# A change to a kernel

A Trainium2 kernel in Tile for eight cores. Each change is traced through the code before it is run; then its result is given, and at the end why.

## The inputs

From the reference program:

~~~python
kernel_name = 'mk_recurrent_d1_jaxref_r8_216fce'
_drawn_inputs = setup_float32
def setup_float32(seed: int=0):
    np.random.seed(seed)
    _w = jnp.asarray
    def _L0_attn_setup():
        import jax, jax.numpy as jnp
        import numpy as np
        B, T, C, H = (2, 256, 256, 16)
        HD = C // H
        BASE = 10000.0
        def _rope_tables(seq_len, d):
            p = jnp.arange(d // 2, dtype=jnp.float32)
            theta = jnp.power(BASE, -2.0 ** p / d)
            pos = jnp.arange(1, seq_len + 1, dtype=jnp.float32)[:, None]
            c = pos * theta
            ang = jnp.concatenate([c, c], axis=-1)
            return (jnp.cos(ang), jnp.sin(ang))
        def _rope(x):
            d = x.shape[-1]
            cos, sin = _rope_tables(x.shape[-2], d)
            half = d // 2
            x_rot = jnp.concatenate([-x[..., half:], x[..., :half]], axis=-1)
            return x * cos + x_rot * sin
        key = jax.random.key(0)
        k1, k2, k3 = jax.random.split(key, 3)
        x = jax.random.normal(k1, (B, T, C), dtype=jnp.float32)
        Wqkv = jax.random.normal(k2, (3 * C, C), dtype=jnp.float32) * 0.02
        bqkv = jnp.zeros((3 * C,), dtype=jnp.float32)
        Wo = jax.random.normal(k3, (C, C), dtype=jnp.float32) * 0.02
        bo = jnp.zeros((C,), dtype=jnp.float32)
        return {'x': x, 'Wqkv': Wqkv, 'bqkv': bqkv, 'Wo': Wo, 'bo': bo}
    _L0_attn_in = _L0_attn_setup()
    def _L0_ffn_setup():
        import math
        import jax, jax.numpy as jnp
        import numpy as np
        DIM = 256
        RANK = 8
        B, T = (4, 512)
        def _orthogonal(key, n):
            a = jax.random.normal(key, (n, n), dtype=jnp.float32)
            q, r = jnp.linalg.qr(a)
            q = q * jnp.sign(jnp.diagonal(r))[None, :]
            return q
        key = jax.random.key(0)
        kx, kf = jax.random.split(key)
        x = jax.random.normal(kx, (B, T, DIM), dtype=jnp.float32)
        fkeys = jax.random.split(kf, RANK)
        factors = jnp.stack([_orthogonal(fkeys[r], DIM) * (r + 1) ** (-0.5) for r in range(RANK)])
        bias = jnp.zeros((DIM,), dtype=jnp.float32)
        return {'x': x, 'factors': factors, 'bias': bias}
    _L0_ffn_in = _L0_ffn_setup()
    _d = {'L0_attn_x': _L0_attn_in['x'], 'L0_attn_Wqkv': _L0_attn_in['Wqkv'], 'L0_attn_bqkv': _L0_attn_in['bqkv'], 'L0_attn_Wo': _L0_attn_in['Wo'], 'L0_attn_bo': _L0_attn_in['bo'], 'L0_ffn_factors': _L0_ffn_in['factors'], 'L0_ffn_bias': _L0_ffn_in['bias']}
    _x0 = _d['L0_attn_x']
    _d['L0_attn_x'] = jax.random.normal(jax.random.fold_in(jax.random.key(0), 1), (4, 512, 256), dtype=_x0.dtype)
    del _x0
    return _d
def setup_float32(seed=0):
    import zlib
    import numpy as np
    out = dict(_drawn_inputs(seed))
    spreads = {'L0_attn_bqkv': (0.0, 0.754), 'L0_attn_bo': (0.0, 0.397), 'L0_ffn_bias': (0.0, 0.8)}
    factors = {'L0_attn_Wqkv': 8.0, 'L0_attn_Wo': 4.974}
    for name, (base, spread) in spreads.items():
        noise = np.random.default_rng([zlib.crc32(name.encode()), seed]).standard_normal(out[name].shape)
        drawn = base * np.exp(spread * noise) if base else spread * noise
        out[name] = jnp.asarray(drawn.astype(out[name].dtype))
    for name, factor in factors.items():
        out[name] = (out[name] * factor).astype(out[name].dtype)
    return out
def setup_inputs():
    return {k: jnp.asarray(v).astype(jnp.bfloat16) for k, v in setup_float32(0).items()}
~~~

## The kernel

This version passes the check below.

~~~python
import numpy as np
import ml_dtypes
import concourse.bass as bass
import concourse.tile as tile
from concourse import mybir
F32 = mybir.dt.float32
BF = mybir.dt.bfloat16
F16 = mybir.dt.float16
AF = mybir.ActivationFunctionType
OP = mybir.AluOpType
PSUM = bass.MemoryType.PSUM
MROW = 22
def input_shard_spec():
    return {"L0_attn_x": (("core_a", "core_b"), None, None)}
def _consts():
    ident = np.eye(128)
    sel = np.zeros((128, 256))
    for h in range(8):
        base = (h // 4) * 128 + (h % 4) * 32
        for e in range(16):
            sel[h * 16 + e, base + e] = 1.0
        for d in range(8):
            sel[h * 16 + d + 8, base + 16 + d] = -1.0
            sel[h * 16 + d, base + 16 + d + 8] = 1.0
    dup = np.zeros((128, 128))
    for a in range(128):
        for b in range(128):
            if a // 32 == b // 32 and a % 16 == b % 16 and a % 32 != MROW and b % 32 != MROW:
                dup[a, b] = 0.25
    for j in range(8):
        sel[:, 32 * j + MROW] = 0.0
    id2 = np.zeros((128, 128))
    id2[:64, :64] = np.eye(64)
    id2[:64, 64:] = np.eye(64)
    main = np.concatenate([ident, sel, dup, id2], axis=1).astype(ml_dtypes.bfloat16)
    p = np.arange(8, dtype=np.float32)
    theta = np.power(np.float32(10000.0), (-(np.float32(2.0) ** p) / np.float32(16))).astype(np.float32)
    pos = np.arange(1, 513, dtype=np.float32)[:, None]
    c = (pos * theta).astype(np.float32)
    ang = np.concatenate([c, c], axis=-1).astype(np.float64)
    tab = np.zeros((128, 512))
    for j in range(4):
        tab[32 * j:32 * j + 16] = np.cos(ang).T
        tab[32 * j + 16:32 * j + 32] = np.sin(ang).T
        tab[32 * j + MROW] = 1.0
    tabk = tab.astype(np.float16)
    tabq = np.stack([tab[:, par::2] for par in range(2)]).astype(np.float16)
    mask = np.zeros((2, 128, 384))
    for par in range(2):
        q = np.arange(128)[:, None]
        mask[par, :, :256] = np.where(np.arange(256)[None, :] > 2 * q + par, -1.0e30, 0.0)
        mask[par, :, 256:] = np.where(np.arange(128)[None, :] > 2 * q + par, -1.0e30, 0.0)
    cv = np.zeros((128, 8), dtype=np.float32)
    cv[MROW::32, 4:] = -1.0
    return main, tabk, tabq, mask.astype(ml_dtypes.bfloat16), cv
def kernel(tc, ins, outs):
    nc = tc.nc
    x = ins["L0_attn_x"]
    wqkv, bqkv = ins["L0_attn_Wqkv"], ins["L0_attn_bqkv"]
    wo, bo = ins["L0_attn_Wo"], ins["L0_attn_bo"]
    fac, fb = ins["L0_ffn_factors"], ins["L0_ffn_bias"]
    out = outs[0]
    main_np, tabk_np, tabq_np, mask_np, cv_np = _consts()
    main_d = nc.inline_tensor(main_np, name="c_main")
    tabk_d = nc.inline_tensor(tabk_np, name="c_tabk")
    tabq_d = nc.inline_tensor(tabq_np, name="c_tabq")
    cv_d = nc.inline_tensor(cv_np, name="c_cv")
    mask_d = nc.inline_tensor(mask_np, name="c_mask")
    par_g = nc.gpsimd.partition_id() % 2
    par_t = nc.tensor.partition_id() % 2
    with tc.tile_pool(name="sb", bufs=1) as sb, \
            tc.tile_pool(name="mm", bufs=2, space=PSUM) as pmm, \
            tc.tile_pool(name="py", bufs=1, space=PSUM) as py, \
            tc.tile_pool(name="pms", bufs=2, space=PSUM) as pms:
        xr = sb.tile([128, 4, 256], BF, name="xr")
        xv = x.rearrange("one (t p) c -> p (one t) c", p=128)
        nc.scalar.dma_start(out=xr[:], in_=xv)
        cm = sb.tile([128, 640], BF, name="cm")
        cv = sb.tile([128, 8], F32, name="cv")
        nc.scalar.dma_start(out=cv[:], in_=cv_d[:, :])
        nc.sync.dma_start(out=cm[:], in_=main_d[:, :])
        wr = sb.tile([128, 6, 256], BF, name="wr")
        nc.sync.dma_start(out=wr[:], in_=wqkv.rearrange("(r p) c -> p r c", p=128))
        bcol = sb.tile([128, 6], BF, name="bcol")
        nc.scalar.dma_start(out=bcol[:], in_=bqkv.rearrange("(r p) -> p r", p=128), allow_slow_non_contiguous=True)
        tabk = sb.tile([128, 512], F16, name="tabk")
        nc.sync.dma_start(out=tabk[:], in_=tabk_d[:, :])
        tabq = sb.tile([128, 256], F16, name="tabq")
        nc.gpsimd.dma_start(out=tabq[:], in_=tabq_d[bass.ds(par_g, 1), :, :].rearrange("o p c -> p (o c)"))
        mask = sb.tile([128, 384], BF, name="mask")
        nc.gpsimd.dma_start(out=mask[:], in_=mask_d[bass.ds(par_g, 1), :, :].rearrange("o p c -> p (o c)"))
        xq = sb.tile([128, 2, 256], BF, name="xq")
        nc.gpsimd.dma_start(
            out=xq[:],
            in_=x.rearrange("one (t p two) c -> p (one t) two c", p=128, two=2)[:, :, bass.ds(par_g, 1), :].rearrange("p t o c -> p t (o c)"))
        wor = sb.tile([128, 2, 256], BF, name="wor")
        nc.sync.dma_start(out=wor[:], in_=wo.rearrange("(r p) c -> p r c", p=128))
        fr = sb.tile([128, 2, 8, 256], BF, name="fr")
        for cc in range(2):
            nc.sync.dma_start(out=fr[:, cc], in_=fac.rearrange("r (cc p) e -> cc p r e", p=128)[cc])
        fbr = sb.tile([1, 256], BF, name="fbr")
        nc.scalar.dma_start(out=fbr[:], in_=fb[:].unsqueeze(0))
        bor = sb.tile([1, 256], BF, name="bor")
        nc.scalar.dma_start(out=bor[:], in_=bo[:].unsqueeze(0))
        ident = cm[:, 0:128]
        sel = cm[:, 128:384]
        dup = cm[:, 384:512]
        id2 = cm[:, 512:640]
        ones = sb.tile([128, 128], BF, name="ones")
        nc.gpsimd.memset(ones[:], 1.0)
        zero = sb.tile([128, 272], BF, name="zero")
        nc.gpsimd.memset(zero[:], 0.0)
        p0 = sb.tile([128, 16, 256], BF, name="p0")
        p1 = sb.tile([128, 16, 512], BF, name="p1")
        nc.gpsimd.memset(p0[:, :, 0:64], 0.0)
        nc.gpsimd.memset(p1[:, :, 0:64], 0.0)
        vt = sb.tile([128, 4, 16, 17], BF, name="vt")
        nc.gpsimd.memset(vt[:, :, :, 16:17], 1.0)
        eps = sb.tile([128, 1], F32, name="eps")
        nc.vector.memset(eps[:], 1e-5)
        wqk = sb.tile([128, 2, 2, 512], BF, name="wqk")
        for which in range(2):
            ps = pmm.tile([128, 2, 512], F32, tag="mm", name="ps")
            for cc in range(2):
                for rb in range(2):
                    nc.tensor.matmul(ps[:, cc, rb * 256:(rb + 1) * 256],
                                     wr[:, which * 2 + rb, cc * 128:(cc + 1) * 128], sel,
                                     start=True, stop=True)
            for cc in range(2):
                if cc == 0:
                    nc.vector.tensor_copy(wqk[:, which, cc], ps[:, cc])
                else:
                    nc.scalar.copy(wqk[:, which, cc], ps[:, cc])
        wv = sb.tile([128, 2, 256], BF, name="wv")
        wot = sb.tile([128, 2, 256], BF, name="wot")
        ps = pms.tile([128, 2, 256], BF, tag="ms", name="ps")
        for cc in range(2):
            for rb in range(2):
                nc.tensor.transpose(ps[:, cc, rb * 128:(rb + 1) * 128], wr[:, 4 + rb, cc * 128:(cc + 1) * 128], ident)
        nc.scalar.copy(wv[:], ps[:])
        ps = pms.tile([128, 2, 256], BF, tag="ms", name="ps")
        for cc in range(2):
            for rb in range(2):
                nc.tensor.transpose(ps[:, cc, rb * 128:(rb + 1) * 128], wor[:, rb, cc * 128:(cc + 1) * 128], ident)
        nc.scalar.mul(wot[:], ps[:], 0.5)
        bps = pms.tile([128, 8], F32, tag="ms", name="bps")
        for rb in range(4):
            for gl in range(2):
                nc.tensor.matmul(bps[:, rb * 2 + gl:rb * 2 + gl + 1], sel[:, gl * 128:(gl + 1) * 128],
                                 bcol[:, rb:rb + 1], start=True, stop=True)
        bpos = sb.tile([128, 8], F32, name="bpos")
        nc.vector.tensor_tensor(bpos[:], bps[:], cv[:], OP.add)
        xn = sb.tile([128, 4, 256], BF, name="xn")
        st = sb.tile([128, 4, 6], F32, name="st")
        mv = sb.tile([128, 4, 2], F32, name="mv")
        rs = sb.tile([128, 4], F32, name="rs")
        for t in range(4):
            nc.vector.bn_stats(st[:, t], xr[:, t])
            nc.vector.bn_aggr(mv[:, t], st[:, t])
        nc.scalar.activation(rs[:], mv[:, :, 1], AF.Sqrt, bias=eps[:])
        nc.vector.reciprocal(rs[:], rs[:])
        for t in range(4):
            nc.vector.tensor_scalar(xn[:, t], xr[:, t], mv[:, t, 0:1], rs[:, t:t + 1], OP.subtract, OP.mult)
        nc.scalar.preload_act_table(AF.Exp)
        xnt = sb.tile([128, 2, 256, 2], BF, name="xnt")
        for cc in range(2):
            ps = pms.tile([128, 512], BF, tag="ms", name="ps")
            for t in range(4):
                nc.tensor.transpose(ps[:, t * 128:(t + 1) * 128], xn[:, t, cc * 128:(cc + 1) * 128], ident)
            nc.vector.tensor_copy(xnt[:, cc].rearrange("p a b -> p (a b)"), ps[:])
        qs = sb.tile([128, 4, 256], BF, name="qs")
        ks = sb.tile([128, 4, 512], BF, name="ks")
        qd = sb.tile([128, 4, 256], BF, name="qd")
        qps = pmm.tile([128, 4, 256], F32, tag="mm", name="qps")
        for g in range(4):
            for cc in range(2):
                nc.tensor.matmul(qps[:, g], wqk[:, 0, cc, g * 128:(g + 1) * 128],
                                 xnt[:, cc, :, bass.ds(par_t, 1)].rearrange("p a o -> p (a o)"),
                                 start=(cc == 0), stop=(cc == 1))
            nc.vector.scalar_tensor_tensor(qs[:, g], qps[:, g], bpos[:, g:g + 1], tabq[:], OP.add, OP.mult)
        qdp = pmm.tile([128, 4, 256], F32, tag="mm", name="qdp")
        for g in range(4):
            nc.tensor.matmul(qdp[:, g], dup, qs[:, g], start=True, stop=True)
        for g2 in range(2):
            nc.scalar.copy(qd[:, 2 * g2:2 * g2 + 2], qdp[:, 2 * g2:2 * g2 + 2])
        for g2 in range(2):
            kps = pmm.tile([128, 2, 512], F32, tag="mm", name="kps")
            for gl in range(2):
                g = 2 * g2 + gl
                for cc in range(2):
                    nc.tensor.matmul(kps[:, gl], wqk[:, 1, cc, g * 128:(g + 1) * 128],
                                     xnt[:, cc].rearrange("p a b -> p (a b)"),
                                     start=(cc == 0), stop=(cc == 1))
                nc.vector.scalar_tensor_tensor(ks[:, g], kps[:, gl], bpos[:, 4 + g:5 + g], tabk[:], OP.add, OP.mult)
        for kb in range(4):
            vps = pms.tile([128, 256], F32, tag="ms", name="vps")
            for cc in range(2):
                nc.tensor.matmul(vps[:], xnt[:, cc, kb * 64:(kb + 1) * 64, :].rearrange("p a b -> p (a b)"),
                                 wv[:, cc], start=(cc == 0), stop=(cc == 1))
            nc.scalar.copy(vt[:, kb, :, 0:16], vps[:].rearrange("p (h d) -> p h d", h=16))
        fsum = sb.tile([128, 2, 256], BF, name="fsum")
        fps = pms.tile([128, 2, 256], F32, tag="ms", name="fps")
        for r in range(8):
            nc.tensor.matmul(fps[:], ident, fr[:, :, r, :], start=(r == 0), stop=(r == 7))
        nc.vector.tensor_scalar(fsum[:], fps[:], float(1.0 / np.sqrt(8.0)), None, OP.mult)
        g2t = sb.tile([128, 2, 256], F32, name="g2t")
        th = sb.tile([128, 2, 256], F32, name="th")
        for t in range(2):
            hps = pms.tile([128, 256], F32, tag="ms", name="hps")
            for cc in range(2):
                nc.tensor.matmul(hps[:], xnt[:, cc, t * 128:(t + 1) * 128, bass.ds(par_t, 1)].rearrange("p a o -> p (a o)"),
                                 fsum[:, cc], start=(cc == 0), stop=False)
            nc.tensor.matmul(hps[:], ones[0:1, :], fbr[:], start=False, stop=True)
            nc.scalar.activation(th[:, t], hps[:], AF.Tanh, scale=0.5)
            nc.vector.scalar_tensor_tensor(g2t[:, t], th[:, t], 1.0, hps[:], OP.add, OP.mult)
        cps = pms.tile([128, 256], F32, tag="ms", name="cps")
        half = sb.tile([1, 128], BF, name="half")
        nc.vector.memset(half[:], 0.5)
        for cc in range(2):
            nc.tensor.matmul(cps[:], bcol[:, 4 + cc:5 + cc].to_broadcast([128, 128]), wot[:, cc], start=(cc == 0), stop=False)
        nc.tensor.matmul(cps[:], half[:], bor[:], start=False, stop=True)
        xg = sb.tile([128, 2, 256], F32, name="xg")
        for t in range(2):
            nc.vector.tensor_tensor(xg[:, t], g2t[:, t], cps[:], OP.mult)
            nc.vector.tensor_tensor(xg[:, t], xg[:, t], xq[:, t], OP.add)
        yps = [py.tile([128, 16, 17], F32, name=f"yps{t}") for t in range(2)]
        for t in range(2):
            nc.tensor.matmul(yps[t][:].rearrange("p h d -> p (h d)"), zero[:, 0:128], zero[:, 0:272], start=True, stop=True,
                             skip_group_check=True)
        def pv(t, h, blk, kb):
            src = p0 if t == 0 else p1
            nc.tensor.matmul(yps[t][:, h, :], src[:, h, blk * 128:(blk + 1) * 128], vt[:, kb, h, :],
                             start=False, stop=True, skip_group_check=True)
        o = sb.tile([128, 2, 256], BF, name="o")
        gat = [sb.tile([128, 8, 256], BF, name=f"gat{t}") for t in range(2)]
        ov = out.rearrange("b (t p two) c -> t two p b c", p=128, two=2)
        def finish(t):
            rl = sb.tile([128, 16], F32, name=f"rl{t}")
            nc.vector.reciprocal(rl[:], yps[t][:, :, 16])
            yb = sb.tile([128, 16, 16], BF, name=f"yb{t}")
            nc.vector.tensor_tensor(yb[:], yps[t][:, :, 0:16], rl[:].unsqueeze(2).to_broadcast([128, 16, 16]), OP.mult)
            ytp = pms.tile([128, 2, 128], BF, tag="ms", name="ytp")
            for cc in range(2):
                nc.tensor.transpose(ytp[:, cc], yb[:, cc * 8:(cc + 1) * 8, :].rearrange("p h d -> p (h d)"), ident)
            yt = sb.tile([128, 2, 128], BF, name=f"yt{t}")
            nc.vector.tensor_copy(yt[:], ytp[:])
            sps = pms.tile([128, 256], F32, tag="ms", name="sps")
            for cc in range(2):
                nc.tensor.matmul(sps[:], yt[:, cc], wot[:, cc], start=(cc == 0), stop=(cc == 1))
            tmp = sb.tile([128, 256], F32, name=f"tmp{t}")
            nc.vector.tensor_tensor(tmp[:], sps[:], g2t[:, t], OP.mult)
            nc.vector.tensor_tensor(o[:, t], tmp[:], xg[:, t], OP.add)
            with tc.collective(replica_groups=[list(range(8))], shared_outs=[gat[t][:]], sems=1) as cc_:
                (recv,) = cc_.sems
                inc = cc_.remote_dma_broadcast_einops(gat[t][:], o[:, t], remote_sem=recv, repeat="R p f -> S p R f")
                cc_.wait_inc(recv, inc, acquire=[gat[t][:]])
            for two in range(2):
                nc.sync.dma_start(out=ov[t, two], in_=gat[t][:].rearrange("p (b two) c -> two p b c", two=2)[two])
        mxp = [[sb.tile([128, 128], BF, name=f"mxp{t}{g}") for g in range(4)] for t in range(2)]
        for t in range(2):
            for g in range(4):
                nc.gpsimd.memset(mxp[t][g][:], 0.0)
        qd2 = sb.tile([128, 2, 4, 128], BF, name="qd2")
        def rowmax(t, g):
            nk = 256 * (t + 1)
            for jp in range(2):
                s1 = pmm.tile([128, 2, 512], F32, tag="mm", name="s1")
                for jl in range(2):
                    j = 2 * jp + jl
                    r = slice(32 * j, 32 * j + 32)
                    nc.tensor.matmul(s1[:, jl, 0:nk], qd[r, g, 128 * t:128 * t + 128], ks[r, g, 0:nk], start=True, stop=True)
                    nc.tensor.matmul(s1[:, jl, nk - 256:nk], ident, mask[:, 0:256], start=False, stop=True, skip_group_check=True)
                mo = mxp[t][g][:].rearrange("p (j e) -> p j e", e=32)[:, 2 * jp:2 * jp + 2, MROW]
                nc.vector.tensor_reduce(mo, s1[:, :, 0:nk], mybir.AxisListType.X, OP.max)
            qp2 = pms.tile([128, 128], F32, tag="ms", name="qp2")
            nc.tensor.matmul(qp2[:], dup, qs[:, g, 128 * t:128 * t + 128], start=True, stop=False)
            nc.tensor.matmul(qp2[:], mxp[t][g][:], ident, start=False, stop=True)
            nc.scalar.copy(qd2[:, t, g], qp2[:])
        def probs(t, g):
            for jp in range(2):
                s2 = pmm.tile([128, 2, 512], F32, tag="mm", name="s2")
                blocks = ((1, 0, 64), (0, 64, 0)) if t == 0 else ((3, 0, 64), (2, 64, 0), (1, 192, 0), (0, 320, 0))
                w = 192 if t == 0 else 448
                for jl in range(2):
                    j = 2 * jp + jl
                    r = slice(32 * j, 32 * j + 32)
                    for kb, c0, q0 in blocks:
                        nc.tensor.matmul(s2[:, jl, c0:c0 + 128 - q0], ks[r, g, kb * 128:(kb + 1) * 128],
                                         qd2[r, t, g, q0:128], start=(c0 == 0), stop=True, skip_group_check=True)
                    nc.tensor.matmul(s2[:, jl, 0:128], mask[:, 256:384], id2, start=False, stop=True, skip_group_check=True)
                h0 = 4 * g + 2 * jp
                pt = p0 if t == 0 else p1
                nc.scalar.activation(pt[:, h0:h0 + 2, 64:64 + w], s2[:, :, 0:w], AF.Exp)
                for h in (h0, h0 + 1):
                    for blk, (kb, _, _) in enumerate(blocks):
                        pv(t, h, blk, kb)
        for t in range(2):
            for g in range(4):
                rowmax(t, g)
                probs(t, g)
            finish(t)
~~~

## The check

Each version is built for the chip and then run in the instruction-level simulator with its race detector on. The run must end, and the outputs must be finite and agree with the reference within bounds. A version can fail by a data race, a semaphore race, a deadlock, NaN or inf, wrong values, a read of memory that it has not written, or a refusal by the build. The simulator fills memory that was never written with NaN and refuses most reads of bytes that still belong to an earlier tile. Tile gives a tile its slot at its first write; tiles of one tag take their slots in the order in which the code first writes them, while other ready work may be reordered; a deadlock over slots is found when the kernel is built.

## Change 1, to the kernel above

~~~diff
--- before.py
+++ after.py
@@ -1,14 +1,16 @@
 import numpy as np
 import ml_dtypes
 import concourse.bass as bass
-import concourse.tile as tile
 from concourse import mybir
+from concourse.libnrt import PhysicalAddress, get_dma_mask_from_physical, logical_to_physical_core_id
 F32 = mybir.dt.float32
 BF = mybir.dt.bfloat16
 F16 = mybir.dt.float16
 AF = mybir.ActivationFunctionType
 OP = mybir.AluOpType
+AX = mybir.AxisListType
 PSUM = bass.MemoryType.PSUM
+POOL = mybir.EngineType.Pool
 MROW = 22
 def input_shard_spec():
     return {"L0_attn_x": (("core_a", "core_b"), None, None)}
@@ -22,17 +24,16 @@
         for d in range(8):
             sel[h * 16 + d + 8, base + 16 + d] = -1.0
             sel[h * 16 + d, base + 16 + d + 8] = 1.0
+    for j in range(8):
+        sel[:, 32 * j + MROW] = 0.0
     dup = np.zeros((128, 128))
     for a in range(128):
         for b in range(128):
             if a // 32 == b // 32 and a % 16 == b % 16 and a % 32 != MROW and b % 32 != MROW:
                 dup[a, b] = 0.25
-    for j in range(8):
-        sel[:, 32 * j + MROW] = 0.0
-    id2 = np.zeros((128, 128))
-    id2[:64, :64] = np.eye(64)
-    id2[:64, 64:] = np.eye(64)
-    main = np.concatenate([ident, sel, dup, id2], axis=1).astype(ml_dtypes.bfloat16)
+    q = np.arange(128)
+    mask = np.where(q[None, :] > q[:, None], -1.0e30, 0.0)
+    main = np.concatenate([ident, sel, dup, mask], axis=1).astype(ml_dtypes.bfloat16)
     p = np.arange(8, dtype=np.float32)
     theta = np.power(np.float32(10000.0), (-(np.float32(2.0) ** p) / np.float32(16))).astype(np.float32)
     pos = np.arange(1, 513, dtype=np.float32)[:, None]
@@ -43,16 +44,15 @@
         tab[32 * j:32 * j + 16] = np.cos(ang).T
         tab[32 * j + 16:32 * j + 32] = np.sin(ang).T
         tab[32 * j + MROW] = 1.0
-    tabk = tab.astype(np.float16)
-    tabq = np.stack([tab[:, par::2] for par in range(2)]).astype(np.float16)
-    mask = np.zeros((2, 128, 384))
-    for par in range(2):
-        q = np.arange(128)[:, None]
-        mask[par, :, :256] = np.where(np.arange(256)[None, :] > 2 * q + par, -1.0e30, 0.0)
-        mask[par, :, 256:] = np.where(np.arange(128)[None, :] > 2 * q + par, -1.0e30, 0.0)
-    cv = np.zeros((128, 8), dtype=np.float32)
-    cv[MROW::32, 4:] = -1.0
-    return main, tabk, tabq, mask.astype(ml_dtypes.bfloat16), cv
+    cv = np.zeros((128, 4), dtype=np.float32)
+    cv[MROW::32, 2:] = -1.0
+    return main, tab.astype(np.float16), cv
+def _peer(arm, r):
+    base = arm.logical - arm.logical % 8
+    phys = logical_to_physical_core_id(base + r, arm.node_id_4)
+    here = int(arm) % 128
+    return (PhysicalAddress.from_phys(phys, node_id=arm.node_id_4), get_dma_mask_from_physical(here, phys),
+            bin(get_dma_mask_from_physical(phys, here)).count("1"))
 def kernel(tc, ins, outs):
     nc = tc.nc
     x = ins["L0_attn_x"]
@@ -60,44 +60,36 @@
     wo, bo = ins["L0_attn_Wo"], ins["L0_attn_bo"]
     fac, fb = ins["L0_ffn_factors"], ins["L0_ffn_bias"]
     out = outs[0]
-    main_np, tabk_np, tabq_np, mask_np, cv_np = _consts()
+    main_np, tab_np, cv_np = _consts()
     main_d = nc.inline_tensor(main_np, name="c_main")
-    tabk_d = nc.inline_tensor(tabk_np, name="c_tabk")
-    tabq_d = nc.inline_tensor(tabq_np, name="c_tabq")
+    tab_d = nc.inline_tensor(tab_np, name="c_tab")
     cv_d = nc.inline_tensor(cv_np, name="c_cv")
-    mask_d = nc.inline_tensor(mask_np, name="c_mask")
-    par_g = nc.gpsimd.partition_id() % 2
-    par_t = nc.tensor.partition_id() % 2
+    hp_g = nc.gpsimd.partition_id() % 2
+    hp_t = nc.tensor.partition_id() % 2
     with tc.tile_pool(name="sb", bufs=1) as sb, \
-            tc.tile_pool(name="mm", bufs=2, space=PSUM) as pmm, \
+            tc.tile_pool(name="mm", bufs=3, space=PSUM) as pmm, \
             tc.tile_pool(name="py", bufs=1, space=PSUM) as py, \
-            tc.tile_pool(name="pms", bufs=2, space=PSUM) as pms:
+            tc.tile_pool(name="pms", bufs=1, space=PSUM) as pms:
+        nc.scalar.preload_act_table(AF.Sqrt)
         xr = sb.tile([128, 4, 256], BF, name="xr")
         xv = x.rearrange("one (t p) c -> p (one t) c", p=128)
-        nc.scalar.dma_start(out=xr[:], in_=xv)
+        nc.sync.dma_start(out=xr[:, 0:2], in_=xv[:, 0:2])
         cm = sb.tile([128, 640], BF, name="cm")
-        cv = sb.tile([128, 8], F32, name="cv")
-        nc.scalar.dma_start(out=cv[:], in_=cv_d[:, :])
-        nc.sync.dma_start(out=cm[:], in_=main_d[:, :])
+        nc.scalar.dma_start(out=cm[:], in_=main_d[:, :])
+        nc.sync.dma_start(out=xr[:, 2:4], in_=xv[:, 2:4])
         wr = sb.tile([128, 6, 256], BF, name="wr")
         nc.sync.dma_start(out=wr[:], in_=wqkv.rearrange("(r p) c -> p r c", p=128))
+        cv = sb.tile([128, 4], F32, name="cv")
+        nc.scalar.dma_start(out=cv[:], in_=cv_d[:, :])
         bcol = sb.tile([128, 6], BF, name="bcol")
         nc.scalar.dma_start(out=bcol[:], in_=bqkv.rearrange("(r p) -> p r", p=128), allow_slow_non_contiguous=True)
-        tabk = sb.tile([128, 512], F16, name="tabk")
-        nc.sync.dma_start(out=tabk[:], in_=tabk_d[:, :])
-        tabq = sb.tile([128, 256], F16, name="tabq")
-        nc.gpsimd.dma_start(out=tabq[:], in_=tabq_d[bass.ds(par_g, 1), :, :].rearrange("o p c -> p (o c)"))
-        mask = sb.tile([128, 384], BF, name="mask")
-        nc.gpsimd.dma_start(out=mask[:], in_=mask_d[bass.ds(par_g, 1), :, :].rearrange("o p c -> p (o c)"))
-        xq = sb.tile([128, 2, 256], BF, name="xq")
-        nc.gpsimd.dma_start(
-            out=xq[:],
-            in_=x.rearrange("one (t p two) c -> p (one t) two c", p=128, two=2)[:, :, bass.ds(par_g, 1), :].rearrange("p t o c -> p t (o c)"))
-        wor = sb.tile([128, 2, 256], BF, name="wor")
-        nc.sync.dma_start(out=wor[:], in_=wo.rearrange("(r p) c -> p r c", p=128))
+        tab = sb.tile([128, 512], F16, name="tab")
+        nc.sync.dma_start(out=tab[:], in_=tab_d[:, :])
         fr = sb.tile([128, 2, 8, 256], BF, name="fr")
         for cc in range(2):
             nc.sync.dma_start(out=fr[:, cc], in_=fac.rearrange("r (cc p) e -> cc p r e", p=128)[cc])
+        wor = sb.tile([128, 2, 256], BF, name="wor")
+        nc.sync.dma_start(out=wor[:], in_=wo.rearrange("(r p) c -> p r c", p=128))
         fbr = sb.tile([1, 256], BF, name="fbr")
         nc.scalar.dma_start(out=fbr[:], in_=fb[:].unsqueeze(0))
         bor = sb.tile([1, 256], BF, name="bor")
@@ -105,197 +97,216 @@
         ident = cm[:, 0:128]
         sel = cm[:, 128:384]
         dup = cm[:, 384:512]
-        id2 = cm[:, 512:640]
-        ones = sb.tile([128, 128], BF, name="ones")
-        nc.gpsimd.memset(ones[:], 1.0)
-        zero = sb.tile([128, 272], BF, name="zero")
-        nc.gpsimd.memset(zero[:], 0.0)
-        p0 = sb.tile([128, 16, 256], BF, name="p0")
-        p1 = sb.tile([128, 16, 512], BF, name="p1")
-        nc.gpsimd.memset(p0[:, :, 0:64], 0.0)
-        nc.gpsimd.memset(p1[:, :, 0:64], 0.0)
-        vt = sb.tile([128, 4, 16, 17], BF, name="vt")
-        nc.gpsimd.memset(vt[:, :, :, 16:17], 1.0)
+        mask = cm[:, 512:640]
         eps = sb.tile([128, 1], F32, name="eps")
         nc.vector.memset(eps[:], 1e-5)
-        wqk = sb.tile([128, 2, 2, 512], BF, name="wqk")
+        ones = sb.tile([1, 128], BF, name="ones")
+        nc.gpsimd.memset(ones[:], 1.0)
+        half = sb.tile([1, 128], BF, name="half")
+        nc.gpsimd.memset(half[:], 0.5)
+        mxp = [[sb.tile([128, 128], BF, name=f"mxp{t}{g}") for g in range(2)] for t in range(4)]
+        for t in range(4):
+            for g in range(2):
+                nc.gpsimd.memset(mxp[t][g][:], 0.0)
+        vt = sb.tile([128, 4, 8, 17], BF, name="vt")
+        nc.gpsimd.memset(vt[:, :, :, 16:17], 1.0)
+        gat = [sb.tile([128, 8, 256], BF, name=f"gat{t}") for t in range(4)]
+        for t in range(4):
+            nc.gpsimd.memset(gat[t][:], 0.0)
+        yr = [sb.tile([128, 64], BF, name=f"yr{t}") for t in range(4)]
+        xq = sb.tile([128, 2, 256], BF, name="xq")
+        for t2 in range(2):
+            nc.gpsimd.dma_start(
+                out=xq[64 * t2:64 * t2 + 64],
+                in_=x.rearrange("one (tp t2 q hh) c -> t2 q (one tp) hh c", tp=2, t2=2, hh=2)[t2][:, :, bass.ds(hp_g, 1), :].rearrange("q a o c -> q a (o c)"))
+        def wrow(s, cc):
+            return wr[:, bass.ds(hp_t + 2 * s, 1), cc * 128:(cc + 1) * 128].rearrange("p o c -> p (o c)")
+        wqk = sb.tile([128, 2, 2, 256], BF, name="wqk")
+        ps = pmm.tile([128, 2, 512], F32, tag="mm", name="ps")
         for which in range(2):
-            ps = pmm.tile([128, 2, 512], F32, tag="mm", name="ps")
             for cc in range(2):
-                for rb in range(2):
-                    nc.tensor.matmul(ps[:, cc, rb * 256:(rb + 1) * 256],
-                                     wr[:, which * 2 + rb, cc * 128:(cc + 1) * 128], sel,
-                                     start=True, stop=True)
-            for cc in range(2):
-                if cc == 0:
-                    nc.vector.tensor_copy(wqk[:, which, cc], ps[:, cc])
-                else:
-                    nc.scalar.copy(wqk[:, which, cc], ps[:, cc])
-        wv = sb.tile([128, 2, 256], BF, name="wv")
+                nc.tensor.matmul(ps[:, which, cc * 256:(cc + 1) * 256], wrow(which, cc), sel, start=True, stop=True)
+        nc.scalar.copy(wqk[:, 0].rearrange("p a b -> p (a b)"), ps[:, 0])
+        nc.vector.tensor_copy(wqk[:, 1].rearrange("p a b -> p (a b)"), ps[:, 1])
+        wv = sb.tile([128, 2, 128], BF, name="wv")
         wot = sb.tile([128, 2, 256], BF, name="wot")
-        ps = pms.tile([128, 2, 256], BF, tag="ms", name="ps")
+        ps = pms.tile([128, 2, 128], BF, tag="ms", name="ps")
         for cc in range(2):
-            for rb in range(2):
-                nc.tensor.transpose(ps[:, cc, rb * 128:(rb + 1) * 128], wr[:, 4 + rb, cc * 128:(cc + 1) * 128], ident)
+            nc.tensor.transpose(ps[:, cc], wrow(2, cc), ident)
         nc.scalar.copy(wv[:], ps[:])
-        ps = pms.tile([128, 2, 256], BF, tag="ms", name="ps")
-        for cc in range(2):
-            for rb in range(2):
-                nc.tensor.transpose(ps[:, cc, rb * 128:(rb + 1) * 128], wor[:, rb, cc * 128:(cc + 1) * 128], ident)
-        nc.scalar.mul(wot[:], ps[:], 0.5)
-        bps = pms.tile([128, 8], F32, tag="ms", name="bps")
-        for rb in range(4):
-            for gl in range(2):
-                nc.tensor.matmul(bps[:, rb * 2 + gl:rb * 2 + gl + 1], sel[:, gl * 128:(gl + 1) * 128],
-                                 bcol[:, rb:rb + 1], start=True, stop=True)
-        bpos = sb.tile([128, 8], F32, name="bpos")
+        bps = pms.tile([128, 4], F32, tag="ms", name="bps")
+        for s in range(2):
+            for g in range(2):
+                nc.tensor.matmul(bps[:, 2 * s + g:2 * s + g + 1], sel[:, g * 128:(g + 1) * 128],
+                                 bcol[:, bass.ds(hp_t + 2 * s, 1)], start=True, stop=True)
+        bpos = sb.tile([128, 4], F32, name="bpos")
         nc.vector.tensor_tensor(bpos[:], bps[:], cv[:], OP.add)
         xn = sb.tile([128, 4, 256], BF, name="xn")
         st = sb.tile([128, 4, 6], F32, name="st")
         mv = sb.tile([128, 4, 2], F32, name="mv")
         rs = sb.tile([128, 4], F32, name="rs")
-        for t in range(4):
-            nc.vector.bn_stats(st[:, t], xr[:, t])
-            nc.vector.bn_aggr(mv[:, t], st[:, t])
-        nc.scalar.activation(rs[:], mv[:, :, 1], AF.Sqrt, bias=eps[:])
-        nc.vector.reciprocal(rs[:], rs[:])
-        for t in range(4):
-            nc.vector.tensor_scalar(xn[:, t], xr[:, t], mv[:, t, 0:1], rs[:, t:t + 1], OP.subtract, OP.mult)
+        xnt = sb.tile([128, 2, 512], BF, name="xnt")
+        for hf in range(2):
+            hs = slice(2 * hf, 2 * hf + 2)
+            for t in (2 * hf, 2 * hf + 1):
+                nc.vector.bn_stats(st[:, t], xr[:, t])
+                nc.vector.bn_aggr(mv[:, t], st[:, t])
+            nc.scalar.activation(rs[:, hs], mv[:, hs, 1], AF.Sqrt, bias=eps[:])
+            nc.vector.reciprocal(rs[:, hs], rs[:, hs])
+            for t in (2 * hf, 2 * hf + 1):
+                nc.vector.tensor_scalar(xn[:, t], xr[:, t], mv[:, t, 0:1], rs[:, t:t + 1], OP.subtract, OP.mult)
+            xp = pmm.tile([128, 2, 256], BF, tag="mm", name="xp")
+            for t in range(2):
+                for cc in range(2):
+                    nc.tensor.transpose(xp[:, cc, t * 128:(t + 1) * 128], xn[:, 2 * hf + t, cc * 128:(cc + 1) * 128], ident)
+            nc.scalar.copy(xnt[:, :, 256 * hf:256 * hf + 256], xp[:])
         nc.scalar.preload_act_table(AF.Exp)
-        xnt = sb.tile([128, 2, 256, 2], BF, name="xnt")
-        for cc in range(2):
-            ps = pms.tile([128, 512], BF, tag="ms", name="ps")
-            for t in range(4):
-                nc.tensor.transpose(ps[:, t * 128:(t + 1) * 128], xn[:, t, cc * 128:(cc + 1) * 128], ident)
-            nc.vector.tensor_copy(xnt[:, cc].rearrange("p a b -> p (a b)"), ps[:])
-        qs = sb.tile([128, 4, 256], BF, name="qs")
-        ks = sb.tile([128, 4, 512], BF, name="ks")
-        qd = sb.tile([128, 4, 256], BF, name="qd")
-        qps = pmm.tile([128, 4, 256], F32, tag="mm", name="qps")
-        for g in range(4):
+        qs = sb.tile([128, 2, 512], BF, name="qs")
+        ks = sb.tile([128, 2, 512], BF, name="ks")
+        qd = sb.tile([128, 2, 512], BF, name="qd")
+        for hf in range(2):
+            c = slice(256 * hf, 256 * hf + 256)
+            for s, dst in ((0, qs), (1, ks)):
+                pp = pmm.tile([128, 2, 512], F32, tag="mm", name="pp")
+                for g in range(2):
+                    for cc in range(2):
+                        nc.tensor.matmul(pp[:, g, 0:256], wqk[:, s, cc, g * 128:(g + 1) * 128], xnt[:, cc, c],
+                                         start=(cc == 0), stop=(cc == 1))
+                    nc.vector.scalar_tensor_tensor(dst[:, g, c], pp[:, g, 0:256], bpos[:, 2 * s + g:2 * s + g + 1], tab[:, c], OP.add, OP.mult)
+            qdp = pms.tile([128, 2, 256], F32, tag="ms", name="qdp")
+            for g in range(2):
+                nc.tensor.matmul(qdp[:, g], dup, qs[:, g, c], start=True, stop=True)
+            nc.scalar.copy(qd[:, :, c], qdp[:])
+            vps = pms.tile([128, 2, 128], F32, tag="ms", name="vps")
+            for kl in range(2):
+                kb = 2 * hf + kl
+                for cc in range(2):
+                    nc.tensor.matmul(vps[:, kl], xnt[:, cc, kb * 128:(kb + 1) * 128], wv[:, cc], start=(cc == 0), stop=(cc == 1))
+            nc.scalar.copy(vt[:, 2 * hf:2 * hf + 2, :, 0:16], vps[:].rearrange("p k (h d) -> p k h d", h=8))
+        g2t = sb.tile([128, 2, 256], F32, name="g2t")
+        xg = sb.tile([128, 2, 256], F32, name="xg")
+        def gate():
+            fsum = sb.tile([128, 2, 256], BF, name="fsum")
+            fps = pmm.tile([128, 2, 256], F32, tag="mm", name="fps")
+            for r in range(8):
+                nc.tensor.matmul(fps[:], ident, fr[:, :, r, :], start=(r == 0), stop=(r == 7))
+            nc.scalar.mul(fsum[:], fps[:], float(1.0 / np.sqrt(8.0)))
+            wps = pms.tile([128, 2, 256], BF, tag="ms", name="wps")
             for cc in range(2):
-                nc.tensor.matmul(qps[:, g], wqk[:, 0, cc, g * 128:(g + 1) * 128],
-                                 xnt[:, cc, :, bass.ds(par_t, 1)].rearrange("p a o -> p (a o)"),
-                                 start=(cc == 0), stop=(cc == 1))
-            nc.vector.scalar_tensor_tensor(qs[:, g], qps[:, g], bpos[:, g:g + 1], tabq[:], OP.add, OP.mult)
-        qdp = pmm.tile([128, 4, 256], F32, tag="mm", name="qdp")
-        for g in range(4):
-            nc.tensor.matmul(qdp[:, g], dup, qs[:, g], start=True, stop=True)
-        for g2 in range(2):
-            nc.scalar.copy(qd[:, 2 * g2:2 * g2 + 2], qdp[:, 2 * g2:2 * g2 + 2])
-        for g2 in range(2):
-            kps = pmm.tile([128, 2, 512], F32, tag="mm", name="kps")
-            for gl in range(2):
-                g = 2 * g2 + gl
+                for rb in range(2):
+                    nc.tensor.transpose(wps[:, cc, rb * 128:(rb + 1) * 128], wor[:, rb, cc * 128:(cc + 1) * 128], ident)
+            nc.scalar.mul(wot[:], wps[:], 0.5)
+            th = sb.tile([128, 2, 256], F32, name="th")
+            hh = sb.tile([128, 2, 256], F32, name="hh")
+            hps = pms.tile([128, 2, 256], F32, tag="ms", name="hps")
+            for tp in range(2):
                 for cc in range(2):
-                    nc.tensor.matmul(kps[:, gl], wqk[:, 1, cc, g * 128:(g + 1) * 128],
-                                     xnt[:, cc].rearrange("p a b -> p (a b)"),
-                                     start=(cc == 0), stop=(cc == 1))
-                nc.vector.scalar_tensor_tensor(ks[:, g], kps[:, gl], bpos[:, 4 + g:5 + g], tabk[:], OP.add, OP.mult)
-        for kb in range(4):
-            vps = pms.tile([128, 256], F32, tag="ms", name="vps")
+                    lhs = xnt[:, cc].rearrange("p (tp q hh) -> p tp q hh", tp=2, hh=2)[:, tp, :, bass.ds(hp_t, 1)]
+                    nc.tensor.matmul(hps[:, tp], lhs.rearrange("p q o -> p (q o)"), fsum[:, cc], start=(cc == 0), stop=False)
+                nc.tensor.matmul(hps[:, tp], ones[:], fbr[:], start=False, stop=True)
+            nc.scalar.activation(th[:], hps[:], AF.Tanh, scale=0.5)
+            nc.scalar.copy(hh[:], hps[:])
+            nc.gpsimd.scalar_tensor_tensor(g2t[:], th[:], 1.0, hh[:], OP.add, OP.mult)
+            cps = pms.tile([128, 256], F32, tag="ms", name="cps")
             for cc in range(2):
-                nc.tensor.matmul(vps[:], xnt[:, cc, kb * 64:(kb + 1) * 64, :].rearrange("p a b -> p (a b)"),
-                                 wv[:, cc], start=(cc == 0), stop=(cc == 1))
-            nc.scalar.copy(vt[:, kb, :, 0:16], vps[:].rearrange("p (h d) -> p h d", h=16))
-        fsum = sb.tile([128, 2, 256], BF, name="fsum")
-        fps = pms.tile([128, 2, 256], F32, tag="ms", name="fps")
-        for r in range(8):
-            nc.tensor.matmul(fps[:], ident, fr[:, :, r, :], start=(r == 0), stop=(r == 7))
-        nc.vector.tensor_scalar(fsum[:], fps[:], float(1.0 / np.sqrt(8.0)), None, OP.mult)
-        g2t = sb.tile([128, 2, 256], F32, name="g2t")
-        th = sb.tile([128, 2, 256], F32, name="th")
-        for t in range(2):
-            hps = pms.tile([128, 256], F32, tag="ms", name="hps")
-            for cc in range(2):
-                nc.tensor.matmul(hps[:], xnt[:, cc, t * 128:(t + 1) * 128, bass.ds(par_t, 1)].rearrange("p a o -> p (a o)"),
-                                 fsum[:, cc], start=(cc == 0), stop=False)
-            nc.tensor.matmul(hps[:], ones[0:1, :], fbr[:], start=False, stop=True)
-            nc.scalar.activation(th[:, t], hps[:], AF.Tanh, scale=0.5)
-            nc.vector.scalar_tensor_tensor(g2t[:, t], th[:, t], 1.0, hps[:], OP.add, OP.mult)
-        cps = pms.tile([128, 256], F32, tag="ms", name="cps")
-        half = sb.tile([1, 128], BF, name="half")
-        nc.vector.memset(half[:], 0.5)
-        for cc in range(2):
-            nc.tensor.matmul(cps[:], bcol[:, 4 + cc:5 + cc].to_broadcast([128, 128]), wot[:, cc], start=(cc == 0), stop=False)
-        nc.tensor.matmul(cps[:], half[:], bor[:], start=False, stop=True)
-        xg = sb.tile([128, 2, 256], F32, name="xg")
-        for t in range(2):
-            nc.vector.tensor_tensor(xg[:, t], g2t[:, t], cps[:], OP.mult)
-            nc.vector.tensor_tensor(xg[:, t], xg[:, t], xq[:, t], OP.add)
-        yps = [py.tile([128, 16, 17], F32, name=f"yps{t}") for t in range(2)]
-        for t in range(2):
-            nc.tensor.matmul(yps[t][:].rearrange("p h d -> p (h d)"), zero[:, 0:128], zero[:, 0:272], start=True, stop=True,
-                             skip_group_check=True)
-        def pv(t, h, blk, kb):
-            src = p0 if t == 0 else p1
-            nc.tensor.matmul(yps[t][:, h, :], src[:, h, blk * 128:(blk + 1) * 128], vt[:, kb, h, :],
-                             start=False, stop=True, skip_group_check=True)
-        o = sb.tile([128, 2, 256], BF, name="o")
-        gat = [sb.tile([128, 8, 256], BF, name=f"gat{t}") for t in range(2)]
-        ov = out.rearrange("b (t p two) c -> t two p b c", p=128, two=2)
-        def finish(t):
-            rl = sb.tile([128, 16], F32, name=f"rl{t}")
-            nc.vector.reciprocal(rl[:], yps[t][:, :, 16])
-            yb = sb.tile([128, 16, 16], BF, name=f"yb{t}")
-            nc.vector.tensor_tensor(yb[:], yps[t][:, :, 0:16], rl[:].unsqueeze(2).to_broadcast([128, 16, 16]), OP.mult)
-            ytp = pms.tile([128, 2, 128], BF, tag="ms", name="ytp")
-            for cc in range(2):
-                nc.tensor.transpose(ytp[:, cc], yb[:, cc * 8:(cc + 1) * 8, :].rearrange("p h d -> p (h d)"), ident)
-            yt = sb.tile([128, 2, 128], BF, name=f"yt{t}")
-            nc.vector.tensor_copy(yt[:], ytp[:])
-            sps = pms.tile([128, 256], F32, tag="ms", name="sps")
-            for cc in range(2):
-                nc.tensor.matmul(sps[:], yt[:, cc], wot[:, cc], start=(cc == 0), stop=(cc == 1))
-            tmp = sb.tile([128, 256], F32, name=f"tmp{t}")
-            nc.vector.tensor_tensor(tmp[:], sps[:], g2t[:, t], OP.mult)
-            nc.vector.tensor_tensor(o[:, t], tmp[:], xg[:, t], OP.add)
-            with tc.collective(replica_groups=[list(range(8))], shared_outs=[gat[t][:]], sems=1) as cc_:
-                (recv,) = cc_.sems
-                inc = cc_.remote_dma_broadcast_einops(gat[t][:], o[:, t], remote_sem=recv, repeat="R p f -> S p R f")
-                cc_.wait_inc(recv, inc, acquire=[gat[t][:]])
-            for two in range(2):
-                nc.sync.dma_start(out=ov[t, two], in_=gat[t][:].rearrange("p (b two) c -> two p b c", two=2)[two])
-        mxp = [[sb.tile([128, 128], BF, name=f"mxp{t}{g}") for g in range(4)] for t in range(2)]
-        for t in range(2):
-            for g in range(4):
-                nc.gpsimd.memset(mxp[t][g][:], 0.0)
-        qd2 = sb.tile([128, 2, 4, 128], BF, name="qd2")
+                nc.tensor.matmul(cps[:], bcol[:, 4 + cc:5 + cc].to_broadcast([128, 128]), wot[:, cc], start=(cc == 0), stop=False)
+            nc.tensor.matmul(cps[:], half[:], bor[:], start=False, stop=True)
+            cb = sb.tile([128, 256], F32, name="cb")
+            nc.scalar.copy(cb[:], cps[:])
+            nc.gpsimd.tensor_tensor(xg[:], g2t[:], cb[:].unsqueeze(1).to_broadcast([128, 2, 256]), OP.mult)
+            nc.gpsimd.tensor_tensor(xg[:], xg[:], xq[:], OP.add)
+        qd2 = {}
+        pts = {}
+        yps = {}
         def rowmax(t, g):
-            nk = 256 * (t + 1)
+            nk = 128 * (t + 1)
+            s1 = [pmm.tile([128, 2, 512], F32, tag="mm", name="s1") for _ in range(2)]
+            for j in range(4):
+                r = slice(32 * j, 32 * j + 32)
+                nc.tensor.matmul(s1[j // 2][:, j % 2, 0:nk], qd[r, g, 128 * t:128 * t + 128], ks[r, g, 0:nk], start=True, stop=True)
+            for j in range(4):
+                nc.tensor.matmul(s1[j // 2][:, j % 2, nk - 128:nk], ident, mask, start=False, stop=True, skip_group_check=True)
             for jp in range(2):
-                s1 = pmm.tile([128, 2, 512], F32, tag="mm", name="s1")
-                for jl in range(2):
-                    j = 2 * jp + jl
-                    r = slice(32 * j, 32 * j + 32)
-                    nc.tensor.matmul(s1[:, jl, 0:nk], qd[r, g, 128 * t:128 * t + 128], ks[r, g, 0:nk], start=True, stop=True)
-                    nc.tensor.matmul(s1[:, jl, nk - 256:nk], ident, mask[:, 0:256], start=False, stop=True, skip_group_check=True)
                 mo = mxp[t][g][:].rearrange("p (j e) -> p j e", e=32)[:, 2 * jp:2 * jp + 2, MROW]
-                nc.vector.tensor_reduce(mo, s1[:, :, 0:nk], mybir.AxisListType.X, OP.max)
+                nc.vector.tensor_reduce(mo, s1[jp][:, :, 0:nk], AX.X, OP.max)
+        def qmax(t, g):
             qp2 = pms.tile([128, 128], F32, tag="ms", name="qp2")
             nc.tensor.matmul(qp2[:], dup, qs[:, g, 128 * t:128 * t + 128], start=True, stop=False)
             nc.tensor.matmul(qp2[:], mxp[t][g][:], ident, start=False, stop=True)
-            nc.scalar.copy(qd2[:, t, g], qp2[:])
+            qd2[t, g] = sb.tile([128, 128], BF, name=f"qd2{t}{g}")
+            nc.scalar.copy(qd2[t, g][:], qp2[:])
         def probs(t, g):
+            nk = 128 * (t + 1)
+            s2 = [pmm.tile([128, 2, 512], F32, tag="mm", name="s2") for _ in range(2)]
+            for kb in range(t + 1):
+                for j in range(4):
+                    r = slice(32 * j, 32 * j + 32)
+                    nc.tensor.matmul(s2[j // 2][:, j % 2, kb * 128:kb * 128 + 128], ks[r, g, kb * 128:(kb + 1) * 128],
+                                     qd2[t, g][r, :], start=True, stop=True)
+            for j in range(4):
+                nc.tensor.matmul(s2[j // 2][:, j % 2, nk - 128:nk], mask, ident, start=False, stop=True, skip_group_check=True)
+            pt = sb.tile([128, 4, 512], BF, name=f"pt{t}{g}")
             for jp in range(2):
-                s2 = pmm.tile([128, 2, 512], F32, tag="mm", name="s2")
-                blocks = ((1, 0, 64), (0, 64, 0)) if t == 0 else ((3, 0, 64), (2, 64, 0), (1, 192, 0), (0, 320, 0))
-                w = 192 if t == 0 else 448
-                for jl in range(2):
-                    j = 2 * jp + jl
-                    r = slice(32 * j, 32 * j + 32)
-                    for kb, c0, q0 in blocks:
-                        nc.tensor.matmul(s2[:, jl, c0:c0 + 128 - q0], ks[r, g, kb * 128:(kb + 1) * 128],
-                                         qd2[r, t, g, q0:128], start=(c0 == 0), stop=True, skip_group_check=True)
-                    nc.tensor.matmul(s2[:, jl, 0:128], mask[:, 256:384], id2, start=False, stop=True, skip_group_check=True)
-                h0 = 4 * g + 2 * jp
-                pt = p0 if t == 0 else p1
-                nc.scalar.activation(pt[:, h0:h0 + 2, 64:64 + w], s2[:, :, 0:w], AF.Exp)
-                for h in (h0, h0 + 1):
-                    for blk, (kb, _, _) in enumerate(blocks):
-                        pv(t, h, blk, kb)
-        for t in range(2):
-            for g in range(4):
-                rowmax(t, g)
-                probs(t, g)
-            finish(t)
+                nc.scalar.activation(pt[:, 2 * jp:2 * jp + 2, 0:nk], s2[jp][:, :, 0:nk], AF.Exp)
+            pts[t, g] = pt
+        def pv(t, g):
+            if g == 0:
+                yps[t] = py.tile([128, 8, 17], F32, tag="y", name="yps")
+            for j in range(4):
+                for kb in range(t + 1):
+                    nc.tensor.matmul(yps[t][:, 4 * g + j, :], pts[t, g][:, j, kb * 128:(kb + 1) * 128], vt[:, kb, 4 * g + j, :],
+                                     start=(kb == 0), stop=(kb == t))
+        yts = {}
+        def fin1(t, cc_):
+            rl = sb.tile([128, 8], F32, name=f"rl{t}")
+            nc.vector.reciprocal(rl[:], yps[t][:, :, 16])
+            yb = sb.tile([128, 8, 16], BF, name=f"yb{t}")
+            nc.vector.tensor_tensor(yb[:], yps[t][:, :, 0:16], rl[:].unsqueeze(2).to_broadcast([128, 8, 16]), OP.mult)
+            ytp = pms.tile([128, 128], BF, tag="ms", name="ytp")
+            nc.tensor.transpose(ytp[:], yb[:].rearrange("p h d -> p (h d)"), ident)
+            yt = yts[t] = sb.tile([128, 128], BF, name=f"yt{t}")
+            nc.scalar.copy(yt[:].rearrange("p (hh q) -> p q hh", hh=2), ytp[:].rearrange("p (q hh) -> p q hh", hh=2))
+            for arm in tc.SwitchCoreId([POOL], n=128):
+                me = arm.logical % 8
+                to, dmask, n_in = _peer(arm, me ^ 1)
+                oh = 1 - me % 2
+                cc_.remote_dma(yr[t][:], yt[:, 64 * oh:64 * oh + 64], remote_sem=cc_.sems[t], pid=to.pnc, routing_id=to.rid, dma_engine_mask=dmask)
+                cc_.wait_inc(cc_.sems[t], n_in, acquire=[yr[t][:]])
+        def fin2(t, cc_):
+            tp, t2 = t // 2, t % 2
+            pr = slice(64 * t2, 64 * t2 + 64)
+            sps = pms.tile([128, 256], F32, tag="ms", name="sps")
+            nc.tensor.matmul(sps[pr], yts[t][:, bass.ds(hp_t * 64, 64)], wot[:, bass.ds(hp_t, 1), :].rearrange("p o c -> p (o c)"),
+                             start=True, stop=False)
+            nc.tensor.matmul(sps[pr], yr[t][:], wot[:, bass.ds(1 - hp_t, 1), :].rearrange("p o c -> p (o c)"), start=False, stop=True)
+            tmp = sb.tile([128, 256], F32, name=f"tmp{t}")
+            nc.vector.tensor_tensor(tmp[pr], sps[pr], g2t[pr, tp], OP.mult)
+            nc.vector.tensor_tensor(gat[t][pr, 0, :], tmp[pr], xg[pr, tp], OP.add)
+            for arm in tc.SwitchCoreId([POOL], n=128):
+                me = arm.logical % 8
+                to, dmask, _ = _peer(arm, 0)
+                if me == 0:
+                    cc_.wait_inc(cc_.sems[4 + t], sum(_peer(arm, r)[2] for r in range(1, 8)), acquire=[gat[t][:]])
+                else:
+                    cc_.remote_dma(gat[t][pr, me, :], gat[t][pr, 0, :], remote_sem=cc_.sems[4 + t], pid=to.pnc, routing_id=to.rid,
+                                   dma_engine_mask=dmask)
+            nc.sync.dma_start(out=out.rearrange("b (t q hh) c -> t q b hh c", t=4, hh=2)[t],
+                              in_=gat[t][pr].rearrange("p (b hh) c -> p b hh c", hh=2))
+        units = [(t, g) for t in range(4) for g in range(2)]
+        with tc.collective(replica_groups=[list(range(8))], shared_outs=[gt[:] for gt in gat] + [yy[:] for yy in yr], sems=8) as cc_:
+            gate()
+            rowmax(*units[0])
+            for i, u in enumerate(units):
+                qmax(*u)
+                if i + 1 < len(units):
+                    rowmax(*units[i + 1])
+                probs(*u)
+                if i > 0:
+                    pv(*units[i - 1])
+                    if units[i - 1][1] == 1:
+                        fin1(units[i - 1][0], cc_)
+                    elif units[i - 1][0] > 0:
+                        fin2(units[i - 1][0] - 1, cc_)
+            pv(*units[-1])
+            fin1(3, cc_)
+            fin2(3, cc_)
~~~

### Trace

1. The hunks in order.
 - Imports: gain `_peer` helpers, `AX` and `POOL`.
 - `_consts`: one 128×128 causal mask folded into `cm` (640 columns, as before), a single `tab`, and `cv` as [128,4].
 - Setup: `_peer` is added. Pools become mm 3, py 1, pms 1.
 - Loads: `xr` in halves. `xq` is gathered by token parity into two 64-partition halves.
 - Buffers: `mxp`, `vt`, `gat[0..3]` memset on Pool; `yr[0..3]` not memset.
 - Weights: `wqk`, `wv`, `bpos` are built for 8 heads by the register index `hp_t`.
 - Norm, projection: in halves. `xnt` becomes [128,2,512].
 - `gate()`: moves elementwise work to Pool.
 - Attention: 8 units (t,g) with `rowmax`, `qmax`, `probs`, `pv`.
 - End: `fin1` swaps half results between paired cores, `fin2` collects on core 0. One collective has 8 semaphores.

2. PSUM space. An mm tile [128,2,512] F32 is 4096 B, two banks, so three slots take 6. `yps` is 8·17·4 = 544 B, one bank. The largest pms tile is 2·256·4 = 2048 B, one bank. The total is 8 of 8, which fits. In SBUF the large tiles are about `fr` 8 KiB, `gat` 16 KiB, `pt` 8·4 KiB, far below the limit.

3. Do the constants line up? `sel` maps head h to `(h//4)*128+(h%4)*32`, giving 256 columns. `wrow(s, cc)` picks row block hp, hp+2, hp+4: q, k, v of 8 heads. `bpos` column `2*s+g` matches `cv[MROW::32, 2:] = -1.0`, so only k gets -1 in row 22, where `tab` is 1. `qs` has 0 there, and `dup` excludes it. `qp2` adds `mxp` transposed, so the score product subtracts the row maximum. This closes.

4. Does a later `start=True` in a bank spoil an earlier block in `probs`? For t=3, each bank `s2[j//2][:, j%2]` gets kb=0..3, each `start=True`. The Trainium skill's PSUM page says such a start clears bits, not data, over the bank. Blocks 0..2 keep their data; block 3 sets its own bits last. Then `nk - 128:nk` = 384:512 receives the mask with `start=False` and adds. For t=0 the block is 0:128, likewise. Orientation: `mask` as lhsT with `ident` gives mask[q,k] at [k,q]; `rowmax` uses `ident, mask` for [q,k]. Both are right.

5. Row tiles: each bank takes one j only, then a 128-row mask matmul. That dependency lies within one tile, and different j go to different banks. No collision of distinct 32-row tiles in a bank arises.

6. Slots. `rowmax(i+1)` writes two `s1`, then `probs(i)` writes two `s2`, over three slots. `s2[0]` takes the third; `s2[1]` needs an `s1` freed by `tensor_reduce`, which needs only the `s1` matmuls, queued earlier. No cycle. For pms: `qp2`, `ytp`, `sps` in code order, each freed by a Scalar copy or Vector read. `sps` also needs `yr`, examined in step 9. Tag y: `yps[1]` is first written at i=3 (unit (1,0)), after `fin1(0)` at i=2 read `yps[0]`.

7. Unwritten reads? `pt` is written 0:nk and read up to kb=t. `s1`, `s2` are read 0:nk, both banks written. `pp` is read 0:256. `xq[64*t2:...]` covers 128 partitions over two loads. `sps`, `tmp` are used only at `pr`. `qd2[t, g]` is created in `qmax` before `probs`. `wot` is written in `gate()`, called before `fin2`. All close.

8. Operands: Pool takes `th`, `hh`, `g2t`, `cb`, `xq`, all SBUF; `hh` and `cb` are Scalar copies out of PSUM. `sps[pr]` starts at partition 0 or 64 with 64 columns. `ytp` is bf16 into a bf16 transpose of dense 128 columns. Nothing is refused by a rule stated.

9. The exchange. `yt` is stored as hh*64+q, token 128t+2q+hh. Core me sends `yt[:, 64*oh:...]` with oh the peer's parity, so `yr` holds the peer's heads for the local tokens. `fin2` pairs `yts` with `wot[hp]` and `yr` with `wot[1-hp]`: right. The destination [128,64] is wholly filled, hence no memset is needed. Is the wait right? `n_in` is the popcount of the mask from phys to here, which is the sender's mask. `sems[t]` has one sender and one wait. That the remote increment equals the mask count rests on an unseen builder; the Trainium skill does not say.

10. Could cores deadlock? Each first arm sends before it waits, and `fin1(0)`, `fin2(0)`, `fin1(1)` occur in one shared program. Core 0 in `fin2(0)` waits for seven sends; the other cores need only exchanges already sent by their partner. Core 1 next waits in `fin1(1)` for core 0, which is released after core 1's own `fin2(0)` send. No cycle.

11. Gather. Core r writes slot r of core 0's `gat[t]`; core 0 Vector writes slot 0, so the bytes are disjoint. The wait sums seven sender counts on `sems[4 + t]`, the whole total, so no partial subset passes. Could the `gat` memset overwrite arrivals? It precedes the collective naming `gat` in `shared_outs`, and peers wait for its ready signals. `acquire=[gat[t][:]]` orders the store after the wait. Sender sources are never rewritten.

12. Output mapping: `(b hh)` slot r is batch r//2, parity r%2, and `(t q hh)` matches the token formula. `g2t[pr, tp]` has token 256tp+2(64·t2+q)+hh = 128t+2q+hh, agreeing with `xq`.

13. Other cores store their own result in slot 0 and zeros elsewhere. Is that compared? Previously a broadcast gave every core the full output. The comparing lines are left out. The values are finite through the memset; if every core's copy were checked, values would be wrong. The printed check does not settle this.

14. Weighing: no ordering, slot or value fault follows for core 0. The riskiest new access is the store from `gat[t][pr]`, closed on core 0 by `cc_.wait_inc(cc_.sems[4 + t], sum(...), acquire=[gat[t][:]])`. The remaining doubts are the other cores' outputs and the remote increment count. The forecast is a pass.

Verdict before the run: it passes the check (chance of passing: 72 in 100).

### Result

The version was refused by the build.

~~~text
ValueError: I-311: Engine Pool is invalid for TensorScalarPtr instruction. Must be DVE. A scalar_tensor_tensor runs only on the Vector engine (DVE), and the compiler refuses the program. Use nc.vector.scalar_tensor_tensor
~~~

## Why change 1 failed

Another version passed the same check. Against the failing version (the hunks that bear on the fault; 5 others are left out):

~~~diff
--- before.py
+++ after.py
@@ -206,10 +215,11 @@
                 nc.tensor.matmul(hps[:, tp], ones[:], fbr[:], start=False, stop=True)
             nc.scalar.activation(th[:], hps[:], AF.Tanh, scale=0.5)
             nc.scalar.copy(hh[:], hps[:])
-            nc.gpsimd.scalar_tensor_tensor(g2t[:], th[:], 1.0, hh[:], OP.add, OP.mult)
+            nc.gpsimd.tensor_tensor(th[:], th[:], hh[:], OP.mult)
+            nc.gpsimd.tensor_tensor(g2t[:], th[:], hh[:], OP.add)
             cps = pms.tile([128, 256], F32, tag="ms", name="cps")
             for cc in range(2):
-                nc.tensor.matmul(cps[:], bcol[:, 4 + cc:5 + cc].to_broadcast([128, 128]), wot[:, cc], start=(cc == 0), stop=False)
+                nc.tensor.matmul(cps[:], bcol[:, bass.ds(4 + hp_t if cc == 0 else 5 - hp_t, 1)].to_broadcast([128, 128]), wot[:, cc], start=(cc == 0), stop=False)
             nc.tensor.matmul(cps[:], half[:], bor[:], start=False, stop=True)
             cb = sb.tile([128, 256], F32, name="cb")
             nc.scalar.copy(cb[:], cps[:])
~~~

The line `nc.gpsimd.scalar_tensor_tensor(g2t[:], th[:], 1.0, hh[:], OP.add, OP.mult)` in `gate()` causes the refusal. By the message it lowers to a `TensorScalarPtr` instruction on Pool, and I-311 says that this must run on DVE. That rule comes from the message. The Trainium skill's GPSIMD page names `memset`, `tensor_copy` and `tensor_tensor` for that engine but gives no closed list. The message names no line, yet this is the only `scalar_tensor_tensor` issued on `nc.gpsimd`; the one for `dst` uses `nc.vector`.

Operand memory is not the cause: `hh` is copied out of PSUM by `nc.scalar.copy(hh[:], hps[:])`, so all operands lie in SBUF. The opcode on that engine is refused whatever the data.

In the earlier passing kernel the gate was `nc.vector.scalar_tensor_tensor(g2t[:, t], th[:, t], 1.0, hps[:], OP.add, OP.mult)`. The choice of engine protected it.

The repair replaces the fused line by `nc.gpsimd.tensor_tensor(th[:], th[:], hh[:], OP.mult)` and `nc.gpsimd.tensor_tensor(g2t[:], th[:], hh[:], OP.add)`. As (th + 1)·hh = th·hh + hh, the value is the same up to rounding, and no Pool `TensorScalarPtr` remains. This is a cure for the refusal shown.

On a chip. The build refuses this version, so no program exists and nothing reaches a chip.

The trace in hindsight. Step 8 went wrong. It says "Pool takes `th`, `hh`, `g2t`, `cb`, `xq`, all SBUF" and ends "Nothing is refused by a rule stated". It tested where the operands live and never whether the instruction exists on Pool, closing on the absence of a rule. The printed change moves the gate from `nc.vector.scalar_tensor_tensor` to `nc.gpsimd.scalar_tensor_tensor`, the only fused form on Pool, while the next Pool lines are plain `tensor_tensor`.

Step 10 speaks of core 0 waiting in `fin2(0)` and core 1 in `fin1(1)`. A default `wait_inc` holds no engine; later accesses of `gat[t]` or `yr[t]` wait. The absence of a cycle is not disproved, but the reasoning was off.

The doubts of steps 9 and 13 stay open. The refused version never ran, the printed hunk touches only `gate()`, and 5 hunks of the passing version are left out, so its pass does not show whether the gather on core 0 and the increment counts were kept.

To carry over. When a change moves a Vector instruction to `nc.gpsimd`, check that Pool has that very instruction as well as that its operands are out of PSUM. A `scalar_tensor_tensor` must stay on `nc.vector`, or be split into instructions that Pool has, here `tensor_tensor` steps.
